# A change to a kernel

A Trainium2 kernel in Tile for eight cores. Each change is traced through the code before it is run; then its result is given, and at the end why.

## The inputs

From the reference program:

~~~python
kernel_name = 'mk_sandwich_d2_jaxref_r4_734202'
~~~

The reference program's inputs, by name, type and shape, before any split over the cores:

~~~text
L0_attn_x: bfloat16 [4, 1024, 256]
L0_attn_Wq: bfloat16 [256, 256]
L0_attn_Wk: bfloat16 [256, 256]
L0_attn_Wv: bfloat16 [256, 256]
L0_ffn_theta: bfloat16 [256, 256]
L0_ffn_phi: bfloat16 [256, 256]
L0_ffn_theta_noise: bfloat16 [256, 256]
L0_ffn_phi_noise: bfloat16 [256, 256]
L1_attn_w_qkv: bfloat16 [3, 16, 16, 256]
L1_attn_w_o: bfloat16 [256, 256]
L1_ffn_w1_w: bfloat16 [1024, 256]
L1_ffn_w1_s: bfloat16 [1024]
L1_ffn_w2_w: bfloat16 [1024, 256]
L1_ffn_w2_s: bfloat16 [1024]
L1_ffn_h1_w: bfloat16 [1024, 1024]
L1_ffn_h1_s: bfloat16 [1024]
L1_ffn_h2_w: bfloat16 [1024, 1024]
L1_ffn_h2_s: bfloat16 [1024]
L1_ffn_w3_w: bfloat16 [256, 1024]
L1_ffn_w3_s: bfloat16 [256]
~~~

## The kernel

This version passes the check below. Lines that stand in the diff are not repeated here, as marked.

~~~python
import math
import ml_dtypes
import numpy as np
# ... lines 4 to 10 stand in the diff
ALU = mybir.AluOpType
AX = mybir.AxisListType
GROUPS = [list(range(8))]
EPS = 1e-5
ALL8 = ("core_a", "core_b", "hbm")
def input_shard_spec():
    return {
        "L0_attn_x": (("core_a", "core_b"), None, None),
        "L1_ffn_w1_w": (ALL8, None),
        "L1_ffn_w2_w": (ALL8, None),
        "L1_ffn_h1_w": (ALL8, None),
        "L1_ffn_h2_w": (ALL8, None),
# ... lines 23 to 29 stand in the diff
        own = i[None, :] <= i[:, None]
        oth = (i[None, :] <= i[:, None]) if j == 1 else (i[None, :] < i[:, None])
        t[j, :, 128:256] = np.where(own, 0.0, -1e30)
        t[j, :, 256:384] = np.where(oth, 0.0, -1e30)
        q = np.arange(64)
# ... lines 35 to 48 stand in the diff
    V, S, P, G, D = nc.vector, nc.scalar, nc.tensor, nc.gpsimd, nc.sync
    with (
        tc.sbuf_pool(name="cst", bufs=1) as cst,
        tc.sbuf_pool(name="wk", bufs=2) as wk,
        tc.psum_pool(name="ps", bufs=1) as ps,
    ):
        def psA(shape, dt=F32, name="pa"):
# ... lines 56 to 86 stand in the diff
        D.dma_start(out=w12_n[:, 1], in_=ins["L1_ffn_w2_w"][:])
        h_n = cst.tile([128, 2, 1024], BF, name="h_n")
        D.dma_start(out=h_n[:, 0], in_=ins["L1_ffn_h1_w"][:])
        D.dma_start(out=h_n[:, 1], in_=ins["L1_ffn_h2_w"][:])
        w3_n = load("w3_n", ins["L1_ffn_w3_w"].rearrange("(b p) i -> p b i", p=128), [128, 2, 128], D)
        scal = cst.tile([128, 4, 8], F32, name="scal")
        for n, k in enumerate(["w1_s", "w2_s", "h1_s", "h2_s"]):
# ... lines 94 to 178 stand in the diff
            for db in range(2):
                P.matmul(out=pA[:], lhsT=wqkT[:, 0, db, 128 * ib:128 * (ib + 1)], rhs=wqkT[:, 1, db], start=db == 0, stop=db == 1)
            S.mul(out=A[:, ib], in_=pA[:], mul=1.0 / 16)
        GT = cst.tile([128, 2, 512], BF, name="GT")
        for jb in range(2):
# ... lines 184 to 215 stand in the diff
            for s in range(2):
                for k in range(2):
                    P.matmul(out=sp[:, s, 0:nk], lhsT=GT[:, k, 128 * t:128 * (t + 1)], rhs=xnT[:, k, s, 0:nk], start=k == 0, stop=k == 1)
                    if k == 0:
                        P.matmul(out=sp[:, s, nk - 128:nk], lhsT=ident, rhs=mbias[s], start=False, stop=False, skip_group_check=True)
            nm = wk.tile([128, 1], F32, name="nm")
            V.tensor_reduce(out=nm[:], in_=sp[:, :, 0:nk], axis=AX.XY, op=ALU.max, negate=True)
            pr = wk.tile([128, 2, 512], BF, name="pr")
            sm = wk.tile([128, 1], F32, name="sm")
            S.activation(out=pr[:, :, 0:nk], in_=sp[:, :, 0:nk], func=ACT.Exp, bias=nm[:], accum_out=sm[:])
            prT = wk.tile([128, 2, 4, 128], BF, name="prT")
            for s in range(2):
                transpose_group([pr[:, s, 128 * w:128 * (w + 1)] for w in range(t + 1)], prT[:, s, 0:t + 1], V if s else S)
            U = wk.tile([128, 2, 128], BF, name="U")
            pu = psA([128, 2, 128], name="pu")
            for db in range(2):
                for s in range(2):
# ... lines 233 to 336 stand in the diff
            for k in range(2):
                P.matmul(out=p1[:], lhsT=wall[:, r, k], rhs=x3T[:, k], start=k == 0, stop=k == 1)
            for k in range(2):
                P.matmul(out=p2[:], lhsT=wall[:, r, 2 + k], rhs=x3T[:, k], start=k == 0, stop=k == 1)
            a = wk.tile([128, 512], F32, name="silu", tag="f2k", bufs=4)
            S.activation(out=a[:], in_=p1[:], func=ACT.Silu, scale=scal[:, 0, r:r + 1])
            V.scalar_tensor_tensor(out=hs[0][:, r], in0=p2[:], scalar=scal[:, 1, r:r + 1], in1=a[:], op0=ALU.mult, op1=ALU.mult)
        for n in range(2):
            for r in range(8):
# ... lines 346 to 372 stand in the diff
~~~

## The check

Each version is built for the chip and then run in the instruction-level simulator with its race detector on. The run must end, and the outputs must be finite and agree with the reference within bounds. A version can fail by a data race, a semaphore race, a deadlock, NaN or inf, wrong values, a read of memory that it has not written, or a refusal by the build. The simulator fills memory that was never written with NaN and refuses most reads of bytes that still belong to an earlier tile. Tile gives a tile its slot at its first write; tiles of one tag take their slots in the order in which the code first writes them, while other ready work may be reordered; a deadlock over slots is found when the kernel is built.

## Change 1, to the kernel above

~~~diff
--- before.py
+++ after.py
@@ -4,7 +4,6 @@
 import concourse.bass as bass
 import concourse.tile as tile
 from concourse import mybir
-from concourse.libnrt import PhysicalAddress, get_dma_mask_from_physical, logical_to_physical_core_id
 BF = mybir.dt.bfloat16
 F32 = mybir.dt.float32
 ACT = mybir.ActivationFunctionType
@@ -23,7 +22,7 @@
         "L1_ffn_w3_w": (None, ALL8),
     }
 def const_table():
-    t = np.zeros((2, 128, 128 * 3 + 64), np.float32)
+    t = np.zeros((2, 128, 128 * 3 + 64 + 8), np.float32)
     i = np.arange(128)
     for j in range(2):
         t[j, :, 0:128] = np.eye(128)
@@ -35,14 +34,8 @@
         k = np.arange(64)
         t[j, 0:64, 384:448] = k[:, None] <= q[None, :]
         t[j, 64:128, 384:448] = (k[:, None] <= q[None, :]) if j == 1 else (k[:, None] < q[None, :])
+        t[j, :, 448:456] = i[:, None] // 16 == np.arange(8)[None, :]
     return t.astype(ml_dtypes.bfloat16)
-def send_plan(arm, to_rank):
-    me = arm.logical
-    rank = me % 8
-    dst = logical_to_physical_core_id(me - rank + to_rank(rank), arm.node_id_4, trn_type="TRN2")
-    src = int(arm) % 128
-    pa = PhysicalAddress.from_phys(dst)
-    return rank, pa.pnc, pa.rid, get_dma_mask_from_physical(src, dst)
 def kernel(tc, ins, outs):
     nc = tc.nc
     out = outs[0]
@@ -56,31 +49,38 @@
             return ps.tile(shape, dt, name=name, tag="pa", bufs=4)
         def psS(shape, dt=F32, name="pS"):
             return ps.tile(shape, dt, name=name, tag="pS", bufs=2)
-        jd = D.partition_id() % 2
+        def copy(eng, out, in_):
+            (eng.copy if eng is S else eng.tensor_copy)(out=out, in_=in_)
+        pid_d = D.partition_id()
+        jd = pid_d % 2
+        pid_v = V.partition_id()
         ctab = nc.inline_tensor(const_table(), name="ctab")
         x_src = ins["L0_attn_x"][0].rearrange("(w p two) d -> two p w d", p=128, two=2)
         xb = cst.tile([128, 2, 4, 256], BF, name="xb")
         D.dma_start(out=xb[:, 0], in_=x_src[bass.ds(jd, 1)].rearrange("o p w d -> (o p) w d"))
         D.dma_start(out=xb[:, 1], in_=x_src[bass.ds(1 - jd, 1)].rearrange("o p w d -> (o p) w d"))
-        C = cst.tile([128, 448], BF, name="C")
+        C = cst.tile([128, 456], BF, name="C")
         D.dma_start(out=C[:], in_=ctab[bass.ds(jd, 1)].rearrange("o p c -> (o p) c"))
         ident = C[:, 0:128]
         mbias = [C[:, 128:256], C[:, 256:384]]
         mask01 = C[:, 384:448]
+        hmask = C[:, 448:456]
         def load(nm, src, shape, eng, dt=BF):
             t = cst.tile(shape, dt, name=nm)
             eng.dma_start(out=t[:], in_=src)
             return t
-        wqk_n = cst.tile([128, 2, 2, 256], BF, name="wqk_n")
+        e0 = cst.tile([128, 4096], BF, name="e0", tag="hs1")
+        e1 = cst.tile([128, 4096], BF, name="e1", tag="hs0")
+        wqk_n = e1[:, 0:1024].rearrange("p (n b d) -> p n b d", n=2, b=2)
         S.dma_start(out=wqk_n[:, 0], in_=ins["L0_attn_Wq"].rearrange("(b p) d -> p b d", p=128))
         S.dma_start(out=wqk_n[:, 1], in_=ins["L0_attn_Wk"].rearrange("(b p) d -> p b d", p=128))
-        wv = load("wv", ins["L0_attn_Wv"].rearrange("(b p) d -> p b d", p=128), [128, 2, 256], S)
-        ang = cst.tile([128, 2, 2, 512], BF, name="ang")
-        G.dma_start(out=ang[:, 0, 0], in_=ins["L0_ffn_theta"].rearrange("(b p) d -> p b d", p=128))
-        G.dma_start(out=ang[:, 0, 1], in_=ins["L0_ffn_theta_noise"].rearrange("(b p) d -> p b d", p=128))
-        G.dma_start(out=ang[:, 1, 0], in_=ins["L0_ffn_phi"].rearrange("(b p) d -> p b d", p=128))
-        G.dma_start(out=ang[:, 1, 1], in_=ins["L0_ffn_phi_noise"].rearrange("(b p) d -> p b d", p=128))
-        wqkv_n = load("wqkv_n", ins["L1_attn_w_qkv"].rearrange("q h k m -> (q h k) m").rearrange("(b p) m -> p b m", p=128), [128, 6, 256], D)
+        ang = [cst.tile([128, 2, 512], BF, name=f"ang{n}") for n in range(2)]
+        for n, (a, b) in enumerate([("theta", "theta_noise"), ("phi", "phi_noise")]):
+            (G if n == 0 else S).dma_start(out=ang[n][:, 0], in_=ins["L0_ffn_" + a].rearrange("(b p) d -> p b d", p=128))
+            (G if n == 0 else S).dma_start(out=ang[n][:, 1], in_=ins["L0_ffn_" + b].rearrange("(b p) d -> p b d", p=128))
+        wv_n = load("wv_n", ins["L0_attn_Wv"].rearrange("(b p) d -> p b d", p=128), [128, 2, 256], S)
+        wqkv_n = e1[:, 2048:3584].rearrange("p (b m) -> p b m", b=6)
+        D.dma_start(out=wqkv_n, in_=ins["L1_attn_w_qkv"].rearrange("q h k m -> (q h k) m").rearrange("(b p) m -> p b m", p=128))
         wo_n = load("wo_n", ins["L1_attn_w_o"].rearrange("(b p) d -> p b d", p=128), [128, 2, 256], D)
         w12_n = cst.tile([128, 2, 256], BF, name="w12_n")
         D.dma_start(out=w12_n[:, 0], in_=ins["L1_ffn_w1_w"][:])
@@ -94,85 +94,67 @@
             G.dma_start(out=scal[:, n], in_=ins["L1_ffn_" + k].rearrange("(b p) -> p b", p=128))
         s3 = cst.tile([128, 2], F32, name="s3")
         G.dma_start(out=s3[:], in_=ins["L1_ffn_w3_s"].rearrange("(b p) -> p b", p=128))
-        gat = cst.tile([128, 8, 4, 256], BF, name="gat")
-        G.memset(gat[:], 0.0)
-        vpad = cst.tile([128, 8, 16, 32], BF, name="vpad")
-        G.memset(vpad[:], 0.0)
-        ones = cst.tile([128, 2, 32], BF, name="ones")
-        G.memset(ones[:], 0.0)
-        G.memset(ones[:, 0, 0:16], 1.0)
-        G.memset(ones[:, 1, 16:32], 1.0)
-        S.preload_act_table_set("trig_and_small")
+        epsb = cst.tile([128, 1], F32, name="epsb")
+        V.memset(epsb[:], EPS)
         csT = cst.tile([128, 2, 512], BF, name="csT")
         MAGIC = 12582912.0
+        S.preload_act_table_set("silu_and_others")
         for n in range(2):
+            E = G if n == 0 else V
             a = wk.tile([128, 512], F32, name="ang_a", tag="f2k", bufs=4)
-            G.tensor_tensor(out=a[:], in0=ang[:, n, 0], in1=ang[:, n, 1], op=ALU.add)
+            u = wk.tile([128, 512], F32, name="ang_u", tag="f2k", bufs=4)
+            E.tensor_tensor(out=a[:], in0=ang[n][:, 0], in1=ang[n][:, 1], op=ALU.add)
+            E.tensor_scalar(out=a[:], in0=a[:], scalar1=1.0 / (2 * math.pi), scalar2=0.25 if n == 0 else 0.0, op0=ALU.mult, op1=ALU.add)
+            E.tensor_scalar(out=u[:], in0=a[:], scalar1=MAGIC, scalar2=-MAGIC, op0=ALU.add, op1=ALU.add)
+            E.tensor_tensor(out=a[:], in0=a[:], in1=u[:], op=ALU.subtract)
             if n == 0:
-                G.tensor_scalar(out=a[:], in0=a[:], scalar1=math.pi / 2, scalar2=None, op0=ALU.add)
-            u = wk.tile([128, 512], F32, name="ang_u", tag="f2k", bufs=4)
-            G.tensor_scalar(out=u[:], in0=a[:], scalar1=1.0 / (2 * math.pi), scalar2=MAGIC, op0=ALU.mult, op1=ALU.add)
-            G.tensor_scalar(out=u[:], in0=u[:], scalar1=-MAGIC, scalar2=-2 * math.pi, op0=ALU.add, op1=ALU.mult)
-            G.tensor_tensor(out=a[:], in0=a[:], in1=u[:], op=ALU.add)
-            G.tensor_scalar(out=a[:], in0=a[:], scalar1=-3.1415925, scalar2=3.1415925, op0=ALU.max, op1=ALU.min)
-            S.activation(out=u[:], in_=a[:], func=ACT.Sin)
-            G.tensor_scalar(out=csT[:, :, 256 * n:256 * (n + 1)], in0=u[:].rearrange("p (b o) -> p b o", b=2),
-                            scalar1=-1.0 if n == 0 else 0.0, scalar2=None, op0=ALU.add)
-        S.preload_act_table_set("natural_log_exp_and_others")
-        epsb = cst.tile([128, 1], F32, name="epsb")
-        V.memset(epsb[:], EPS)
-        def rstd_of(mv, n, name, eps=True):
-            r = wk.tile([128, n], F32, name="rstd_" + name, tag="rstd", bufs=6)
-            S.activation(out=r[:], in_=mv, func=ACT.Ln, bias=epsb[:] if eps else 0.0)
+                S.activation(out=u[:], in_=a[:], func=ACT.Sin, scale=6.283185)
+                G.tensor_scalar(out=csT[:, :, 0:256], in0=u[:].rearrange("p (b o) -> p b o", b=2), scalar1=-1.0, scalar2=None, op0=ALU.add)
+            else:
+                S.activation(out=csT[:, :, 256:512], in_=a[:].rearrange("p (b o) -> p b o", b=2), func=ACT.Sin, scale=6.283185)
+        def mean_var(src, mv):
+            st = wk.tile([128, 6], F32, name="st", tag="st", bufs=6)
+            V.bn_stats(out=st[:], in_=src)
+            V.bn_aggr(out=mv, in_=st[:])
+        def rstd_of(var, n, eps=True):
+            r = wk.tile([128, n], F32, name="rstd", tag="rstd", bufs=6)
+            S.activation(out=r[:], in_=var, func=ACT.Ln, bias=epsb[:] if eps else 0.0)
             S.activation(out=r[:], in_=r[:], func=ACT.Exp, scale=-0.5)
             return r
-        def stats(src, name):
-            st = wk.tile([128, 6], F32, name="st_" + name, tag="st", bufs=6)
-            V.bn_stats(out=st[:], in_=src)
-            return st
-        def ln_tile(src, dst, name):
-            st = stats(src, name)
-            mv = wk.tile([128, 2], F32, name="mv_" + name, tag="mv", bufs=6)
-            V.bn_aggr(out=mv[:], in_=st[:])
-            r = rstd_of(mv[:, 1:2], 1, name)
-            V.tensor_scalar(out=dst, in0=src, scalar1=mv[:, 0:1], scalar2=r[:], op0=ALU.subtract, op1=ALU.mult)
-        def post_ln(src, res, dst, name, var_extra=None):
-            st = stats(src, name)
-            mv = wk.tile([128, 2], F32, name="mv_" + name, tag="mv", bufs=6)
-            V.bn_aggr(out=mv[:], in_=st[:])
-            if var_extra is not None:
-                ve = wk.tile([128, 1], F32, name="ve_" + name, tag="ve", bufs=6)
-                V.tensor_tensor(out=ve[:], in0=mv[:, 1:2], in1=var_extra, op=ALU.add)
-                r = rstd_of(ve[:], 1, name, eps=False)
-            else:
-                r = rstd_of(mv[:, 1:2], 1, name)
-            t = wk.tile([128, 256], F32, name="t_" + name, tag="t_post", bufs=3)
-            V.tensor_scalar(out=t[:], in0=src, scalar1=mv[:, 0:1], scalar2=r[:], op0=ALU.subtract, op1=ALU.mult)
-            V.tensor_tensor(out=dst, in0=t[:], in1=res, op=ALU.add)
-        def transpose_group(blocks, dst, eng, scale=None):
-            n = len(blocks)
-            pt = psA([128, n, 128], BF, name="wtp")
+        def rstd_newton(var, n, nm):
+            v = cst.tile([128, n], F32, name="nv" + nm)
+            y = cst.tile([128, n], F32, name="ny" + nm)
+            t = cst.tile([128, n], F32, name="nt" + nm)
+            V.tensor_scalar(out=v[:], in0=var, scalar1=EPS, scalar2=None, op0=ALU.add)
+            V.tensor_scalar(out=t[:].bitcast(mybir.dt.int32), in0=v[:].bitcast(mybir.dt.int32), scalar1=1, scalar2=None, op0=ALU.arith_shift_right)
+            V.tensor_scalar(out=y[:].bitcast(mybir.dt.int32), in0=t[:].bitcast(mybir.dt.int32), scalar1=-1, scalar2=0x5F3759DF, op0=ALU.mult, op1=ALU.add)
+            for _ in range(3):
+                V.tensor_tensor(out=t[:], in0=y[:], in1=y[:], op=ALU.mult)
+                V.tensor_tensor(out=t[:], in0=t[:], in1=v[:], op=ALU.mult)
+                V.tensor_scalar(out=t[:], in0=t[:], scalar1=-0.5, scalar2=1.5, op0=ALU.mult, op1=ALU.add)
+                V.tensor_tensor(out=y[:], in0=y[:], in1=t[:], op=ALU.mult)
+            return y
+        def transpose_group(blocks, dst, eng):
+            pt = psA([128, len(blocks), 128], BF, name="wtp")
             for i, b in enumerate(blocks):
                 P.transpose(out=pt[:, i], in_=b, identity=ident)
-            if scale is not None:
-                eng.tensor_scalar(out=dst, in0=pt[:], scalar1=scale, scalar2=None, op0=ALU.mult)
-            elif eng is S:
-                S.copy(out=dst, in_=pt[:])
-            else:
-                eng.tensor_copy(out=dst, in_=pt[:])
-        xn = cst.tile([128, 2, 4, 256], BF, name="xn")
-        xnT = cst.tile([128, 2, 2, 512], BF, name="xnT")
+            copy(eng, dst, pt[:])
+        xn = e0[:, 0:2048].rearrange("p (s w d) -> p s w d", s=2, w=4)
+        xnT = e0[:, 2048:4096].rearrange("p (k s q) -> p k s q", k=2, s=2)
         for s in range(2):
+            mv0 = cst.tile([128, 4, 2], F32, name=f"mv0{s}")
             for w in range(4):
-                ln_tile(xb[:, s, w], xn[:, s, w], "l0")
-        for s in range(2):
+                mean_var(xb[:, s, w], mv0[:, w])
+            r0 = rstd_newton(mv0[:, :, 1], 4, str(s))
+            for w in range(4):
+                V.tensor_scalar(out=xn[:, s, w], in0=xb[:, s, w], scalar1=mv0[:, w, 0:1], scalar2=r0[:, w:w + 1], op0=ALU.subtract, op1=ALU.mult)
             for k in range(2):
                 transpose_group([xn[:, s, w, 128 * k:128 * (k + 1)] for w in range(4)],
-                                xnT[:, k, s].rearrange("p (w q) -> p w q", w=4), V if k else S)
-        wqkT = cst.tile([128, 2, 2, 256], BF, name="wqkT")
+                                xnT[:, k, s].rearrange("p (w q) -> p w q", w=4), S)
+        wqkT = e1[:, 1024:2048].rearrange("p (n b d) -> p n b d", n=2, b=2)
         for n in range(2):
             transpose_group([wqk_n[:, n, ib, 128 * db:128 * (db + 1)] for db in range(2) for ib in range(2)],
-                            wqkT[:, n].rearrange("p a (b q) -> p (a b) q", b=2), V)
+                            wqkT[:, n].rearrange("p a (b q) -> p (a b) q", b=2), S)
         A = cst.tile([128, 2, 256], BF, name="A")
         for ib in range(2):
             pA = psA([128, 256])
@@ -184,32 +166,33 @@
             pG = psA([128, 512])
             for ib in range(2):
                 P.matmul(out=pG[:], lhsT=A[:, ib, 128 * jb:128 * (jb + 1)], rhs=xnT[:, ib, 0], start=ib == 0, stop=ib == 1)
-            V.tensor_copy(out=GT[:, jb], in_=pG[:])
-        wqkvT = cst.tile([128, 2, 768], BF, name="wqkvT")
-        wqT = cst.tile([128, 2, 2, 256], BF, name="wqT")
-        woT = cst.tile([128, 2, 256], BF, name="woT")
-        send = cst.tile([128, 22, 128], BF, name="send")
-        wall = cst.tile([128, 8, 22, 128], BF, name="wall")
-        for k in range(2):
-            transpose_group([wqkv_n[:, b, 128 * k:128 * (k + 1)] for b in range(6)],
-                            wqkvT[:, k].rearrange("p (b q) -> p b q", b=6), V)
-            transpose_group([wo_n[:, b, 128 * k:128 * (k + 1)] for b in range(2)],
-                            woT[:, k].rearrange("p (b q) -> p b q", b=2), S)
-        G.memset(wqT[:], 0.0)
-        for v in range(2):
-            G.tensor_scalar(
-                out=wqT[:, :, v].rearrange("p m (h two k) -> p m h two k", two=2, k=16)[:, :, :, v],
-                in0=wqkvT[:, :, 0:256].rearrange("p m (h two k) -> p m h two k", two=2, k=16)[:, :, :, v],
-                scalar1=0.25, scalar2=None, op0=ALU.mult)
-        w3_s = cst.tile([128, 2, 128], BF, name="w3_s")
-        for b in range(2):
-            G.tensor_scalar(out=w3_s[:, b], in0=w3_n[:, b], scalar1=s3[:, b:b + 1], scalar2=None, op0=ALU.mult)
-        transpose_group([w12_n[:, n, 128 * k:128 * (k + 1)] for n in range(2) for k in range(2)] + [w3_s[:, b] for b in range(2)][:0],
-                        send[:, 0:4], S)
-        transpose_group([h_n[:, 0, 128 * k:128 * (k + 1)] for k in range(8)], send[:, 4:12], V)
-        transpose_group([h_n[:, 1, 128 * k:128 * (k + 1)] for k in range(8)], send[:, 12:20], S)
-        transpose_group([w3_s[:, b] for b in range(2)], send[:, 20:22], V)
-        x1 = cst.tile([128, 4, 256], F32, name="x1")
+            copy(S if jb else V, GT[:, jb], pG[:])
+        def centre(dst, src, eng, nm):
+            for b in range(2):
+                mv = cst.tile([128, 2], F32, name=f"cm_{nm}{b}")
+                mean_var(src[b], mv[:])
+                eng.tensor_scalar(out=dst[b], in0=src[b], scalar1=mv[:, 0:1], scalar2=None, op0=ALU.subtract)
+        wv = cst.tile([128, 2, 256], BF, name="wv")
+        centre([wv[:, b] for b in range(2)], [wv_n[:, b] for b in range(2)], G, "wv")
+        def post_ln(src, res, dst, var_extra=None):
+            mv = wk.tile([128, 2], F32, name="mv", tag="mv", bufs=6)
+            mean_var(src, mv[:])
+            if var_extra is not None:
+                V.tensor_tensor(out=mv[:, 1:2], in0=mv[:, 1:2], in1=var_extra, op=ALU.add)
+            r = rstd_of(mv[:, 1:2], 1, eps=var_extra is None)
+            V.scalar_tensor_tensor(out=dst, in0=src, scalar=r[:], in1=res, op0=ALU.mult, op1=ALU.add)
+        def pre_norm_T(x, dst, eng, nm):
+            mv = wk.tile([128, 2], F32, name="mvp", tag="mv", bufs=6)
+            mean_var(x, mv[:])
+            r = rstd_of(mv[:, 1:2], 1)
+            xnb = wk.tile([128, 256], BF, name="xnb", tag="xnb", bufs=3)
+            V.tensor_scalar(out=xnb[:], in0=x, scalar1=mv[:, 0:1], scalar2=r[:], op0=ALU.subtract, op1=ALU.mult)
+            transpose_group([xnb[:, 128 * k:128 * (k + 1)] for k in range(2)], dst, eng)
+        x2 = [cst.tile([128, 256], F32, name=f"x2_{t}") for t in range(4)]
+        x2kv = [cst.tile([128, 2, 2, 2, 64], BF, name=f"x2kv{t}") for t in range(4)]
+        xs = [cst.tile([128, 2, 128], BF, name=f"xs{t}") for t in range(4)]
+        xall = [cst.tile([128, 8, 256], BF, name=f"xall{t}") for t in range(4)]
+        loaded6 = False
         for t in range(4):
             nk = 128 * (t + 1)
             sp = psS([128, 2, 512])
@@ -233,104 +216,130 @@
                     for w in range(t + 1):
                         P.matmul(out=pu[:, db], lhsT=xn[:, s, w, 128 * db:128 * (db + 1)], rhs=prT[:, s, w],
                                  start=(s == 0 and w == 0), stop=(s == 1 and w == t))
-            V.tensor_copy(out=U[:], in_=pu[:])
+            copy(S, U[:], pu[:])
             py = psA([128, 256], name="py")
             for db in range(2):
                 P.matmul(out=py[:], lhsT=U[:, db], rhs=wv[:, db], start=db == 0, stop=db == 1)
             se = wk.tile([128, 1], F32, name="se")
             V.tensor_scalar(out=se[:], in0=sm[:], scalar1=sm[:], scalar2=EPS, op0=ALU.mult, op1=ALU.mult)
-            post_ln(py[:], xb[:, 0, t], x1[:, t], "a0", var_extra=se[:])
-        def pre_norm_T(xs, dstT, name):
-            xnb = wk.tile([128, 4, 256], BF, name="xnb_" + name, tag="xnb", bufs=1)
-            for t in range(4):
-                ln_tile(xs[:, t], xnb[:, t], name)
-                transpose_group([xnb[:, t, 128 * k:128 * (k + 1)] for k in range(2)],
-                                dstT[:, :, 128 * t:128 * (t + 1)], V if t % 2 else S)
-        x1T = cst.tile([128, 2, 512], BF, name="x1T")
-        pre_norm_T(x1, x1T, "f0")
-        x2 = cst.tile([128, 4, 256], F32, name="x2")
-        for t in range(4):
+            x1 = wk.tile([128, 256], F32, name="x1", bufs=3)
+            post_ln(py[:], xb[:, 0, t], x1[:], var_extra=se[:])
+            x1T = wk.tile([128, 2, 128], BF, name="x1T", bufs=2)
+            pre_norm_T(x1[:], x1T[:], S, "f0")
             pf = psA([128, 512], name="pf")
             for k in range(2):
-                P.matmul(out=pf[:], lhsT=x1T[:, k, 128 * t:128 * (t + 1)], rhs=csT[:, k], start=k == 0, stop=k == 1)
+                P.matmul(out=pf[:], lhsT=x1T[:, k], rhs=csT[:, k], start=k == 0, stop=k == 1)
             sq = wk.tile([128, 512], F32, name="sq", tag="f2k", bufs=4)
             S.activation(out=sq[:], in_=pf[:], func=ACT.Square)
             z = wk.tile([128, 256], F32, name="z")
-            V.tensor_tensor(out=z[:], in0=sq[:, 0:256], in1=sq[:, 256:512], op=ALU.add)
-            V.tensor_scalar(out=z[:], in0=z[:], scalar1=2.0 ** -60, scalar2=None, op0=ALU.max)
+            V.scalar_tensor_tensor(out=z[:], in0=sq[:, 0:256], scalar=2.0 ** -60, in1=sq[:, 256:512], op0=ALU.max, op1=ALU.add)
             S.activation(out=z[:], in_=z[:], func=ACT.Ln)
             S.activation(out=z[:], in_=z[:], func=ACT.Exp, scale=0.5)
-            post_ln(z[:], x1[:, t], x2[:, t], "f0p")
-        x2T = cst.tile([128, 2, 2, 512], BF, name="x2T")
-        pre_norm_T(x2, x2T[:, 0], "a1")
-        with tc.collective(replica_groups=GROUPS, shared_outs=[x2T[:, 1]], sems=1, stream="xc") as cc:
-            for arm in tc.SwitchCoreId([mybir.EngineType.Pool], n=256):
-                rank, pnc, rid, mask = send_plan(arm, lambda r: r ^ 1)
-                cc.remote_dma(x2T[:, 1], x2T[:, 0], remote_sem=cc.sems[0], pid=pnc, routing_id=rid, dma_engine_mask=mask)
-                cc.wait_inc(cc.sems[0], bin(mask).count("1"), acquire=[x2T[:, 1]])
+            mv = wk.tile([128, 2], F32, name="mvz", tag="mv", bufs=6)
+            mean_var(z[:], mv[:])
+            r = rstd_of(mv[:, 1:2], 1)
+            V.tensor_scalar(out=z[:], in0=z[:], scalar1=mv[:, 0:1], scalar2=r[:], op0=ALU.subtract, op1=ALU.mult)
+            V.tensor_tensor(out=x2[t][:], in0=z[:], in1=x1[:], op=ALU.add)
+            pre_norm_T(x2[t][:], xs[t][:], S, "a1")
+            V.tensor_copy(out=x2kv[t][:, :, :, 0], in_=xs[t][:].rearrange("p k (b q) -> p k b q", b=2))
+            with tc.collective(replica_groups=GROUPS, shared_outs=[xall[t][:]], sems=1, stream=f"xc{t}") as cc:
+                inc = cc.remote_dma_broadcast_einops(
+                    xall[t][:], xs[t][:].rearrange("p k q -> p (k q)"), remote_sem=cc.sems[0], repeat="R p f -> S p R f")
+                cc.wait_inc(cc.sems[0], inc, acquire=[xall[t][:]])
+            V.tensor_copy(out=x2kv[t][:, :, :, 1], in_=xall[t][:].rearrange("p (a j) f -> p a j f", j=2)[:, bass.ds(pid_v // 2, 1), bass.ds(1 - pid_v % 2, 1)].rearrange("p a j (k b q) -> p (a j k) b q", k=2, b=2))
+        wqkvT = cst.tile([128, 2, 768], BF, name="wqkvT")
+        woT = cst.tile([128, 2, 256], BF, name="woT")
+        wo_c = cst.tile([128, 2, 256], BF, name="wo_c")
+        send = cst.tile([128, 22, 128], BF, name="send")
+        wall = cst.tile([128, 8, 22, 128], BF, name="wall")
+        for k in range(2):
+            transpose_group([wqkv_n[:, b, 128 * k:128 * (k + 1)] for b in range(6)],
+                            wqkvT[:, k].rearrange("p (b q) -> p b q", b=6), V)
+            transpose_group([wo_n[:, b, 128 * k:128 * (k + 1)] for b in range(2)],
+                            wo_c[:, k].rearrange("p (b q) -> p b q", b=2), V)
+        centre([woT[:, b] for b in range(2)], [wo_c[:, b] for b in range(2)], G, "wo")
+        w3_s = cst.tile([128, 2, 128], BF, name="w3_s")
+        for b in range(2):
+            G.tensor_scalar(out=w3_s[:, b], in0=w3_n[:, b], scalar1=s3[:, b:b + 1], scalar2=None, op0=ALU.mult)
+        transpose_group([w12_n[:, n, 128 * k:128 * (k + 1)] for n in range(2) for k in range(2)], send[:, 0:4], V)
+        transpose_group([h_n[:, 0, 128 * k:128 * (k + 1)] for k in range(8)], send[:, 4:12], V)
+        transpose_group([h_n[:, 1, 128 * k:128 * (k + 1)] for k in range(8)], send[:, 12:20], V)
+        w3_c = cst.tile([128, 2, 128], BF, name="w3_c")
+        transpose_group([w3_s[:, b] for b in range(2)], w3_c[:], V)
+        mv3 = cst.tile([128, 2], F32, name="mv3")
+        mean_var(w3_c[:].rearrange("p b q -> p (b q)"), mv3[:])
+        G.tensor_scalar(out=send[:, 20:22], in0=w3_c[:], scalar1=mv3[:, 0:1], scalar2=None, op0=ALU.subtract)
         with tc.collective(replica_groups=GROUPS, shared_outs=[wall[:]], sems=1, stream="wc") as cc:
             inc = cc.remote_dma_broadcast_einops(
                 wall[:].rearrange("p r b q -> p r (b q)"), send[:].rearrange("p b q -> p (b q)"), remote_sem=cc.sems[0], repeat="R p f -> S p R f")
             cc.wait_inc(cc.sems[0], inc, acquire=[wall[:]])
-        qT = cst.tile([128, 2, 2, 512], BF, name="qT")
-        kT = cst.tile([128, 2, 8, 2, 64], BF, name="kT")
-        for T in range(2):
-            for v in range(2):
-                pq = psA([128, 512], name="pq")
+        hm = cst.tile([128, 8, 128], BF, name="hm")
+        V.tensor_copy(out=hm[:], in_=hmask.unsqueeze(2).to_broadcast([128, 8, 128]))
+        peh = [cst.tile([128, 8, 128], BF, name=f"peh{n}") for n in range(2)]
+        for n in range(2):
+            G.memset(peh[n][:], 0.0)
+        kT = [cst.tile([128, 2, 2, 128], BF, name=f"kT{t}") for t in range(4)]
+        va = [cst.tile([128, 2, 16, 17], BF, name=f"va{t}") for t in range(4)]
+        for t in range(4):
+            G.memset(va[t][:], 1.0)
+        x3 = [cst.tile([128, 256], F32, name=f"x3_{t}") for t in range(4)]
+        x3T = cst.tile([128, 2, 512], BF, name="x3T")
+        hu = 0
+        for t in range(4):
+            pq = psA([128, 2, 128], name="pq")
+            for T in range(2):
                 for k in range(2):
-                    P.matmul(out=pq[:], lhsT=wqT[:, k, v, 128 * T:128 * (T + 1)], rhs=x2T[:, 0, k], start=k == 0, stop=k == 1)
-                V.tensor_copy(out=qT[:, T, v], in_=pq[:])
-            for s in range(2):
-                pk = psA([128, 512], name="pk")
+                    P.matmul(out=pq[:, T], lhsT=wqkvT[:, k, 128 * T:128 * (T + 1)], rhs=xs[t][:, k], start=k == 0, stop=k == 1)
+            qs = wk.tile([128, 2, 128], BF, name="qs")
+            V.tensor_scalar(out=qs[:], in0=pq[:], scalar1=0.25, scalar2=None, op0=ALU.mult)
+            qm = wk.tile([128, 2, 8, 128], BF, name="qm")
+            for T in range(2):
+                V.tensor_tensor(out=qm[:, T], in0=hm[:], in1=qs[:, T].unsqueeze(1).to_broadcast([128, 8, 128]), op=ALU.mult)
+            pk = psA([128, 2, 256], name="pk")
+            for T in range(2):
                 for k in range(2):
-                    P.matmul(out=pk[:], lhsT=wqkvT[:, k, 256 + 128 * T:256 + 128 * (T + 1)], rhs=x2T[:, s, k], start=k == 0, stop=k == 1)
-                S.copy(out=kT[:, T, :, s], in_=pk[:].rearrange("p (b q) -> p b q", b=8))
-        for kb in range(8):
-            pv = psA([128, 256], name="pv")
-            for k in range(2):
-                for s in range(2):
-                    P.matmul(out=pv[64 * s:64 * s + 64], lhsT=x2T[:, s, k, 64 * kb:64 * (kb + 1)], rhs=wqkvT[:, k, 512:768], start=k == 0, stop=k == 1)
-            for v in range(2):
-                V.tensor_copy(
-                    out=vpad[:, kb].rearrange("p (h two) c -> p h two c", two=2)[:, :, v, 16 * v:16 * v + 16],
-                    in_=pv[:].rearrange("p (h two k) -> p h two k", two=2, k=16)[:, :, v])
-        aT = cst.tile([128, 2, 512], BF, name="aT")
-        for T in range(2):
-            acc = psA([128, 512], name="acc")
-            den = psA([128, 512], name="den")
-            for kb in range(8):
-                q0 = 64 * kb
-                for v in range(2):
-                    for rp in range(2):
-                        sp = psS([128, 2, 512], name="sp")
-                        for r2 in range(2):
-                            r = 2 * rp + r2
-                            P.matmul(out=sp[:, r2, q0:512], lhsT=kT[32 * r:32 * r + 32, T, kb].rearrange("p s q -> p (s q)"),
-                                     rhs=qT[32 * r:32 * r + 32, T, v, q0:512], start=True, stop=True)
-                        pe = wk.tile([128, 2, 512], BF, name="pe", bufs=4)
-                        S.activation(out=pe[:, :, q0:512], in_=sp[:, :, q0:512], func=ACT.Exp)
+                    P.matmul(out=pk[:, T], lhsT=wqkvT[:, k, 256 + 128 * T:256 + 128 * (T + 1)],
+                             rhs=x2kv[t][:, k].rearrange("p b s q -> p (b s q)"), start=k == 0, stop=k == 1)
+            copy(V, kT[t][:].rearrange("p T b q -> p T (b q)"), pk[:])
+            pv = psA([128, 2, 256], name="pv")
+            for b in range(2):
+                for k in range(2):
+                    P.matmul(out=pv[:, b], lhsT=x2kv[t][:, k, b].rearrange("p s q -> p (s q)"), rhs=wqkvT[:, k, 512:768], start=k == 0, stop=k == 1)
+            copy(V, va[t][:, :, :, 0:16], pv[:].rearrange("p b (h c) -> p b h c", c=16))
+            acc = psA([128, 16, 17], name="acc")
+            for kb in range(2 * t + 2):
+                for T in range(2):
+                    half = kb == 2 * t + 1
+                    q0 = 64 if half else 0
+                    sp = psS([128, 8, 128], name="sp")
+                    for g in range(2):
+                        P.matmul(out=sp[:, 4 * g:4 * g + 4, q0:128], lhsT=kT[kb // 2][:, T, kb % 2],
+                                 rhs=qm[:, T, 4 * g:4 * g + 4, q0:128], start=True, stop=True)
+                    if half:
+                        pe = peh[hu % 2]
+                        hu += 1
+                    else:
+                        pe = wk.tile([128, 8, 128], BF, name="pe", bufs=4)
+                    S.activation(out=pe[:, :, q0:128], in_=sp[:, :, q0:128], func=ACT.Exp)
+                    if kb >= 2 * t:
                         V.tensor_tensor(out=pe[:, :, q0:q0 + 64], in0=pe[:, :, q0:q0 + 64],
-                                        in1=mask01.unsqueeze(1).to_broadcast([128, 2, 64]), op=ALU.mult)
-                        for r2 in range(2):
-                            r = 2 * rp + r2
-                            h = 2 * (4 * T + r) + v
-                            st = kb == 0 and v == 0
-                            en = kb == 7 and v == 1
-                            P.matmul(out=acc[32 * r:32 * r + 32, q0:512], lhsT=vpad[:, kb, h], rhs=pe[:, r2, q0:512], start=st, stop=en, skip_group_check=True)
-                            P.matmul(out=den[32 * r:32 * r + 32, q0:512], lhsT=ones[:, v], rhs=pe[:, r2, q0:512], start=st, stop=en, skip_group_check=True)
-            rc = wk.tile([128, 512], F32, name="rc", tag="f2k", bufs=4)
-            V.reciprocal(out=rc[:], in_=den[:])
-            V.tensor_tensor(out=aT[:, T], in0=acc[:], in1=rc[:], op=ALU.mult)
-        x3 = cst.tile([128, 4, 256], F32, name="x3")
-        for t in range(4):
+                                        in1=mask01.unsqueeze(1).to_broadcast([128, 8, 64]), op=ALU.mult)
+                    for h in range(8):
+                        P.matmul(out=acc[:, 8 * T + h], lhsT=pe[:, h], rhs=va[kb // 2][:, kb % 2, 8 * T + h],
+                                 start=kb == 0 and T == 0 and h == 0, stop=half, skip_group_check=True)
+            rc = wk.tile([128, 16], F32, name="rc")
+            V.reciprocal(out=rc[:], in_=acc[:, :, 16])
+            at = wk.tile([128, 16, 16], BF, name="at")
+            V.tensor_tensor(out=at[:], in0=acc[:, :, 0:16], in1=rc[:].unsqueeze(2).to_broadcast([128, 16, 16]), op=ALU.mult)
+            aT = wk.tile([128, 2, 128], BF, name="aT")
+            atf = at[:].rearrange("p h c -> p (h c)")
+            transpose_group([atf[:, 128 * k:128 * (k + 1)] for k in range(2)], aT[:], V)
             po = psA([128, 256], name="po")
             for k in range(2):
-                P.matmul(out=po[:], lhsT=aT[:, k, 128 * t:128 * (t + 1)], rhs=woT[:, k], start=k == 0, stop=k == 1)
-            post_ln(po[:], x2[:, t], x3[:, t], "a1p")
-        x3T = cst.tile([128, 2, 512], BF, name="x3T")
-        pre_norm_T(x3, x3T, "f1")
-        S.preload_act_table_set("silu_and_others")
-        hs = [cst.tile([128, 8, 512], BF, name=f"h{n}") for n in range(3)]
+                P.matmul(out=po[:], lhsT=aT[:, k], rhs=woT[:, k], start=k == 0, stop=k == 1)
+            post_ln(po[:], x2[t][:], x3[t][:])
+            pre_norm_T(x3[t][:], x3T[:, :, 128 * t:128 * (t + 1)], V, "f1")
+        hs = [cst.tile([128, 8, 512], BF, name=f"h{n}", tag=f"hs{n % 2}") for n in range(3)]
         for r in range(8):
             p1 = psA([128, 512], name="p1")
             p2 = psA([128, 512], name="p2")
@@ -346,27 +355,18 @@
                 p1 = psA([128, 512], name="ph")
                 for k in range(8):
                     P.matmul(out=p1[:], lhsT=wall[:, r, 4 + 8 * n + k], rhs=hs[n][:, k], start=k == 0, stop=k == 7)
-                S.activation(out=hs[n + 1][:, r], in_=p1[:], func=ACT.Gelu, scale=scal[:, 2 + n, r:r + 1])
-        o = cst.tile([128, 4, 256], BF, name="o")
-        S.preload_act_table_set("natural_log_exp_and_others")
+                last = S.activation(out=hs[n + 1][:, r], in_=p1[:], func=ACT.Gelu, scale=scal[:, 2 + n, r:r + 1])
+        gat = [cst.tile([128, 8, 256], BF, name=f"gat{t}") for t in range(4)]
+        with tc.issue_after(last.ins):
+            S.preload_act_table_set("natural_log_exp_and_others")
         for t in range(4):
             pf = psA([128, 256], name="pf3")
             for k in range(8):
                 P.matmul(out=pf[:], lhsT=hs[2][:, k, 128 * t:128 * (t + 1)], rhs=wall[:, k, 20:22].rearrange("p b q -> p (b q)"), start=k == 0, stop=k == 7)
-            post_ln(pf[:], x3[:, t], o[:, t], "f1p")
-        with tc.collective(replica_groups=GROUPS, shared_outs=[gat[:]], sems=1, stream="gc") as cc:
-            for arm in tc.SwitchCoreId([mybir.EngineType.Pool], n=256):
-                rank, pnc, rid, mask = send_plan(arm, lambda r: 0)
-                cc.remote_dma(gat[:, rank], o[:], remote_sem=cc.sems[0], pid=pnc, routing_id=rid, dma_engine_mask=mask)
-                if rank == 0:
-                    tot = 0
-                    me = arm.logical
-                    for r in range(8):
-                        src = logical_to_physical_core_id(me + r, arm.node_id_4, trn_type="TRN2")
-                        tot += bin(get_dma_mask_from_physical(src, int(arm) % 128)).count("1")
-                    cc.wait_inc(cc.sems[0], tot, acquire=[gat[:]])
-        for b in range(4):
-            dst = out[b].rearrange("(w p two) d -> two p w d", p=128, two=2)
-            for j in range(2):
-                eng = D if j == 0 else S
-                eng.dma_start(out=dst[j], in_=gat[:, 2 * b + j])
+            o = wk.tile([128, 256], BF, name="o", bufs=4)
+            post_ln(pf[:], x3[t][:], o[:])
+            with tc.collective(replica_groups=GROUPS, shared_outs=[gat[t][:]], sems=1, stream=f"gc{t}") as cc:
+                inc = cc.remote_dma_broadcast_einops(gat[t][:], o[:], remote_sem=cc.sems[0], repeat="R p f -> S p R f")
+                cc.wait_inc(cc.sems[0], inc, acquire=[gat[t][:]])
+            dst = out.rearrange("b (w p two) d -> w p b two d", p=128, two=2)[t]
+            (D if t % 2 == 0 else S).dma_start(out=dst.rearrange("p b two d -> p (b two) d") if False else dst, in_=gat[t][:].rearrange("p (b two) d -> p b two d", two=2))
~~~

### Trace

1. Inventory, in diff order.
 - Imports, `const_table`, `send_plan`: the table grows to 456 columns (head mask in 448:456); the send helper goes.
 - Loads: `C` is [128, 456]. `e0` (tag `hs1`) and `e1` (tag `hs0`) hold views `wqk_n`, `wqkT`, `wqkv_n`, `xn`, `xnT`. `ang` is split in two. `pid_v` is new.
 - Setup: the memsets of `gat`, `vpad` and `ones` go. The angle chain is recast in turns. Newton rstd and centred weights are added.
 - Attention 0 and ffn 0: fused per `t`. `xs`, `x2kv` and `xall` are per `t`, with four collectives `xc{t}`.
 - Weights: moved after that loop, just before `wc`.
 - Attention 1: `qm`, `kT`, `va`, `peh`; `acc` is [128, 16, 17] in one bank.
 - Tail: `hs` tiles share two tags; four `gc{t}` broadcasts and stores.

2. Do the views of `e1` overlap? `wqk_n` takes 0:1024, `wqkT` 1024:2048, `wqkv_n` 2048:3584. They are disjoint, and 3584:4096 is neither written nor read. `e0` splits at 2048 between `xn` (2·4·256) and `xnT` (2·2·512). All views are written before they are read.

3. Can tags `hs0` and `hs1` deadlock? The order on `hs0` is `e1`, `h0`, `h2`. `e1` is last read by the `wqkv_n` transposes, which need nothing from `h0`. `h2` is first written at n=1, and `h0` is last read at n=0 by `rhs=hs[n][:, k]`. On `hs1`, `h1` follows `e0`, last read by the `pu` matmuls at t=3. Each release comes from work ahead of the next write, so no cycle forms. All are 8192 bytes.

4. Space, in bytes per partition, padded to 32. For `cst`: `xb` 4096, `C` 928, e-tiles 16384, `ang` 4096, `wv_n`/`wo_n`/`w12_n` 3072, `h_n` 4096, `w3_n` 512, `scal`/`s3`/`epsb` 192, `csT` 2048, Newton and `mv0` 256, `A` 1024, `GT` 2048, `wv` and its means 1088 make 39840. `x2`, `x2kv`, `xs`, `xall` add 26624: 66464. `wqkvT`, `woT`, `wo_c`, `send`, `wall` add 55808: 122272. The means and w3 tiles add 1120: 123392. `hm`, `peh`, `kT`, `va`, `x3`, `x3T` add 20736: 144128. `gat` adds 16384: 160512.
 For `wk`: `f2k` 8192, rstd/st/mv 576, nm/sm/se 192, `pr` and `prT` 8192, `U` 1024, `x1` 3072, `x1T` 1024, `z` 2048, `xnb` 1536, `qs` 1024, `qm` 8192, `pe` 8192, `rc` 128, `at` and `aT` 2048, `o` 2048: 47488.
 The total is 208000. The Trainium skill's SBUF page leaves about 208 KiB after the descriptor scratch. It fits with about 4,800 to spare. In PSUM, tag `pa` takes 4 × 1 bank and `pS` 2 × 2: eight banks.

5. The angles. `a` is in turns and `u` is its rounding through MAGIC, each ALU stage being fp32. The difference lies in [-0.5, 0.5], and 0.5 × 6.283185 = 3.1415925, below pi. The cosine's quarter turn is `0.25`, and -1 is still added for n=0. Values agree with the old chain. `f2k` has four slots for a, u, a, u, then `sq`.

6. Newton rstd. The seed `-1 * t + 0x5F3759DF` runs in fp32, inexact above 2^24. Is that harmful? The error is on the order of a hundred units in a 23-bit mantissa, and three iterations follow. `v` is at least EPS, so nothing diverges.

7. Dropping the mean. `post_ln` now omits the subtraction for `py`, `po` and `pf`. `centre` subtracts each row's mean over the 256 outputs of `wv` and `woT`, and `mv3` does so for w3. Each product row then has mean zero up to bf16 rounding. The `z` path is not centred and keeps `scalar1=mv[:, 0:1]`. That is consistent.

8. The exchange. Rank r's slot is `xall[:, r]`. The reader takes a = pid//2 and j = 1 - pid%2, the partner in the same batch: core 0 reads slot 1, core 5 slot 4. The shape is (1·1·2, 2, 64), matching `x2kv[t][:, :, :, 1]`. `wait_inc(..., acquire=[xall[t][:]])` precedes the copy. Each `xall{t}` has its own slot, so no earlier tile is hit by a remote write. All cores run the same collective order, so the waits are mutual but satisfiable.

9. Scores. `kT[...][:, T, kb % 2]` contracts 128 channels, eight heads of 16; `qm` zeroes all but head h through `hm`, where partition//16 == h. Each g writes at most 4·128 fp32, inside one bank. Query scaling 0.25 sits in `qs`. For t=0: kb=0 covers queries 0:128 and masks 0:64; kb=1 covers and masks 64:128. For t=3, kb 0..5 are unmasked, 6 masks 0:64, 7 is the half. Keys are own 64, then other 64, as `mask01` has them.

10. Does the half block read unwritten `pe`? The matmul takes all 128 columns of `pe[:, h]`, but Exp fills 64:128. `G.memset(peh[n][:], 0.0)` supplies 0:64, and no later write touches them. Zero weights add nothing.

11. `acc`: only kb=0, T=0, h=0 has `start`. By the Trainium skill's PSUM page that clears the bits of the whole bank. Heads 1..15 then overwrite at their first write and accumulate at kb=1 and later, on disjoint 17-column ranges. Could another head go first? TensorE keeps issue order, and h=0 is issued first from the same `pe`; T=1 needs a later Exp. The other groups in shared banks (`pu`, `pq`, `pk`, `pv`) finish before the next `start`. Column 16 of `va` stays 1.0, so it is the denominator; it holds at least the diagonal key.

12. Engine rules. Pool touches only SBUF (`wv_n`, `wo_c`, `w3_c` among others). `scalar_tensor_tensor` and the `at` product have one PSUM input each. PSUM writes from engines are none; transposes fill at most 8·128 bf16, one bank.

13. The removed `gat` memset: rank 0 alone used to receive. Now every core receives all eight slots before the store, so nothing unwritten is read. The store index w=t, b, two matches slot 2b+j.

14. Activation tables: Sin under a `silu_and_others` preload. The ScalarE page says a pass places a load before any activation that needs one, so a wrong preload costs time.

15. No fault follows from the lines. The riskiest new access is the `acc` bank with a single `start`, closed by `start=kb == 0 and T == 0 and h == 0` on the first-issued matmul. Residual risk lies in the nine collective streams and the margin of about 4,800 bytes. The forecast is a pass.

Verdict before the run: it passes the check (chance of passing: 77 in 100).

### Result

The version passed the check.

## Why change 1 passed

A near version produced NaN or inf:

~~~text
concourse.bass_interp.WorkerFailure: Worker process crashed during simulation: 1 (exit code 1), 2 (exit code 1), 3 (exit code 1), 4 (exit code 1), 5 (exit code 1)
Worker 1 raised bass_rust.NonfiniteError: rc_903 has 15360 nonfinite elements, 46.875%
(The other workers' errors are in this exception's `raised`, and on stderr.)
~~~

From that version to this one:

~~~diff
--- before.py
+++ after.py
@@ -327,5 +327,5 @@
                     for h in range(8):
                         P.matmul(out=acc[:, 8 * T + h], lhsT=pe[:, h], rhs=va[kb // 2][:, kb % 2, 8 * T + h],
-                                 start=kb == 0, stop=half, skip_group_check=True)
+                                 start=kb == 0 and T == 0 and h == 0, stop=half, skip_group_check=True)
             rc = wk.tile([128, 16], F32, name="rc")
             V.reciprocal(out=rc[:], in_=acc[:, :, 16])
~~~

The easiest place to break is `acc`, one PSUM bank shared by sixteen head groups of 17 columns. The deciding rule is on the Trainium skill's PSUM page: a matmul that starts a group clears the written-bits of its whole bank on the quadrants it writes; one without the flag then overwrites where the bit is clear. `start=kb == 0 and T == 0 and h == 0` clears once, so every other head overwrites at kb=0 and adds afterwards.

The near version had `start=kb == 0`, so each of sixteen matmuls cleared the bank and only the last head, T=1 h=7, kept its bits. At t=0, kb=1 comes next and is the half block. Its `peh` columns 0:64 are zero, so for fifteen heads it overwrote query rows 0:64 with zero, column 16 included. `V.reciprocal(out=rc[:], in_=acc[:, :, 16])` then divides by zero: 15 × 64 = 960 of 128 × 16 = 2048 elements, exactly the message's 46.875%. Its count of 15360 is sixteen times 960, a scale the message does not explain. For t above 0, kb=1 covers all rows, so kb=0 would be lost and values would be finite but wrong (not run).

On a chip. No chip run of this version is shown, and a pass in the simulator leaves that open.

The trace in hindsight. The forecast was right. Step 11 decided it: it named the single `start`, the whole-bank clear and the overwrite by heads 1..15, which is what the near run violates. Step 10 gives the other half, the zero columns of `peh`, harmless only while the earlier sums survive. One detail of step 12 is too broad: the `scalar_tensor_tensor` that writes `z` reads only `sq` and has no PSUM input, so the limit of one PSUM input still holds. The byte total recounts to 208000, leaving about 4,800 of about 212,800. The pass settles, for this check, the doubts left in step 15: the nine collective streams and the space margin.

To carry over. When several accumulation groups are packed into one PSUM bank on the same quadrants and stay open across a loop, check that only the first matmul issued there carries the start flag (or, after a memset to 0, none) and that the groups use disjoint columns.
